# A change to a kernel

A Trainium2 kernel in Tile for eight cores. Each change is traced through the code before it is run; then its result is given, and at the end why.

## The inputs

From the reference program:

~~~python
kernel_name = 'mk_flamingo_gated_d2_seqx_r4_914268'
~~~

The reference program's inputs, by name, type and shape, before any split over the cores:

~~~text
x: bfloat16 [8, 512, 256]
ctx_1024: bfloat16 [8, 1601, 256]
g_xattn: bfloat16 [2]
g_ffn: bfloat16 [2]
L0_xattn_Wv: bfloat16 [256, 256]
L0_xattn_Wk: bfloat16 [256, 256]
L0_xattn_Wq: bfloat16 [256, 256]
L0_xattn_Wo: bfloat16 [256, 256]
L0_xattn_bo: bfloat16 [256]
L0_ffn_Wr: bfloat16 [256, 4]
L0_ffn_br: bfloat16 [4]
L0_ffn_We1: bfloat16 [4, 256, 1024]
L0_ffn_be1: bfloat16 [4, 1024]
L0_ffn_We2: bfloat16 [4, 1024, 256]
L0_ffn_be2: bfloat16 [4, 256]
L1_xattn_Q_weight: bfloat16 [256, 256]
L1_xattn_K_weight: bfloat16 [256, 256]
L1_xattn_V_weight: bfloat16 [256, 256]
L1_xattn_Q_A: bfloat16 [16, 256]
L1_xattn_Q_B: bfloat16 [256, 16]
L1_xattn_K_A: bfloat16 [16, 256]
L1_xattn_K_B: bfloat16 [256, 16]
L1_xattn_V_A: bfloat16 [16, 256]
L1_xattn_V_B: bfloat16 [256, 16]
L1_xattn_O_weight: bfloat16 [256, 256]
L1_ffn_gamma: bfloat16 [256]
L1_ffn_beta: bfloat16 [256]
L1_ffn_w_q: bfloat16 [2048, 256]
L1_ffn_keys: bfloat16 [8, 64, 2, 128]
L1_ffn_key_in: bfloat16 [4096, 256]
L1_ffn_key_out: bfloat16 [4096, 256]
~~~

## The kernel

This version passes the check below.

~~~python
from contextlib import ExitStack
import ml_dtypes
import numpy as np
import concourse.bass as bass
import concourse.tile as tile
from concourse import mybir
from concourse.kernels.custom_comms.mesh import tile_mesh_allgather_device
F32 = mybir.dt.float32
BF = mybir.dt.bfloat16
I32 = mybir.dt.int32
ALU = mybir.AluOpType
ACTF = mybir.ActivationFunctionType
AX = mybir.AxisListType
P = 128
S = 512
D = 256
NK = 1601
KT = 13
KLAST = NK - 12 * P
H = 16
NB = 4
LN_EPS = 1e-5
GROUPS = [list(range(8))]
SAFE = 60.0
SLOT_NS = 900
CH = [(0, 512), (512, 512), (1024, 512), (1536, NK - 1536)]
def input_shard_spec():
    ax = ("core_a", "core_b", "hbm")
    return {"x": (ax, None, None), "ctx_1024": (ax, None, None)}
def kernel(tc, ins, outs):
    nc = tc.nc
    V, A, G, T = nc.vector, nc.scalar, nc.gpsimd, nc.tensor
    out = outs[0]
    def kn(kt):
        return P if kt < 12 else KLAST
    def inline(arr, name):
        return nc.inline_tensor(arr, name=name)[:, :]
    with ExitStack() as top:
        const = top.enter_context(tc.sbuf_pool(name="const", bufs=1))
        small = top.enter_context(tc.sbuf_pool(name="small", bufs=4))
        def ctile(shape, dt, name, pool=const):
            return pool.tile(shape, dt, name=name, tag=name)
        ident = ctile([P, P], BF, "ident")
        nc.sync.dma_start(out=ident[:], in_=inline(np.eye(P).astype(ml_dtypes.bfloat16), "c_ident"))
        x_sb = ctile([P, 4, D], BF, "x_sb")
        nc.scalar.dma_start(out=x_sb[:], in_=ins["x"][0, :, :].rearrange("(t p) d -> p t d", p=P))
        x3 = ctile([P, 4, D], F32, "x3")
        xT3 = ctile([P, 2, S], BF, "xT3")
        bst = ctile([P, 2, NB, 6], F32, "bst")
        key_inT = ctile([P, 2, 32, P], BF, "key_inT")
        Wc = ctile([P, 2, 1024], BF, "Wc")
        cols = ctile([P, 36], F32, "cols")
        th = ctile([P, 4], F32, "th")
        neghalf = ctile([P, 4], F32, "neghalf")
        G.memset(neghalf[:], -0.5)
        onesrow = ctile([P, P], BF, "onesrow")
        zz = ctile([P, 512], BF, "zz")
        G.memset(zz[:], 0.0)
        with ExitStack() as ph1:
            w1 = ph1.enter_context(tc.sbuf_pool(name="w1", bufs=1))
            st0 = ph1.enter_context(tc.sbuf_pool(name="st0", bufs=1))
            def load_w(key, eng, pool=w1):
                t = ctile([P, 2, D], BF, "raw_" + key, pool)
                eng.dma_start(out=t[:], in_=ins[key][:, :].rearrange("(c p) d -> p c d", p=P))
                return t
            ctx = ctile([P, KT, D], BF, "ctx", st0)
            wk = load_w("L0_xattn_Wk", nc.scalar, st0)
            for k0 in (0, 4, 8):
                nc.sync.dma_start(out=ctx[:, k0 : k0 + 4, :], in_=ins["ctx_1024"][0, k0 * P : (k0 + 4) * P, :].rearrange("(t p) d -> p t d", p=P))
            wq = load_w("L0_xattn_Wq", nc.scalar, st0)
            nc.sync.dma_start(out=ctx[0:KLAST, 12, :], in_=ins["ctx_1024"][0, 12 * P : NK, :])
            wv = load_w("L0_xattn_Wv", nc.scalar, st0)
            gts = ctile([P, 4], BF, "gts")
            nc.scalar.dma_start(out=gts[:, 0:2], in_=ins["g_xattn"][:].partition_broadcast(P))
            nc.scalar.dma_start(out=gts[:, 2:4], in_=ins["g_ffn"][:].partition_broadcast(P))
            aug_np = np.zeros((P, 1), np.float32)
            aug_np[16::32] = 1.0
            aug = ctile([P, 1], F32, "aug")
            nc.sync.dma_start(out=aug[:], in_=inline(aug_np, "c_aug"))
            gm_np = np.zeros((P, 4), np.float32)
            for g in range(4):
                gm_np[32 * g : 32 * g + 32, g] = 1.0
            gmask = ctile([P, 4], F32, "gmask")
            nc.sync.dma_start(out=gmask[:], in_=inline(gm_np, "c_gm"))
            onesf = ctile([P, 1], F32, "onesf")
            G.memset(onesf[:], 1.0)
            wo = load_w("L0_xattn_Wo", nc.sync)
            rows = ctile([36, P], BF, "rows", w1)
            nc.sync.dma_start(out=rows[0:32], in_=ins["L0_ffn_be1"][:, :].rearrange("e (c p) -> (e c) p", p=P))
            nc.sync.dma_start(out=rows[32:34], in_=ins["L1_ffn_gamma"][:].rearrange("(c p) -> c p", p=P))
            nc.sync.dma_start(out=rows[34:36], in_=ins["L1_ffn_beta"][:].rearrange("(c p) -> c p", p=P))
            kys = ctile([P, 8, P], BF, "kys", w1)
            nc.sync.dma_start(out=kys[:], in_=ins["L1_ffn_keys"][:, :, :, :].rearrange("h k p d -> h (k p) d").transpose([1, 0, 2]))
            Wr = ctile([P, 2, 4], BF, "Wr", w1)
            nc.sync.dma_start(out=Wr[:], in_=ins["L0_ffn_Wr"][:, :].rearrange("(c p) e -> p c e", p=P))
            br = ctile([P, 4], BF, "br", w1)
            nc.sync.dma_start(out=br[:], in_=ins["L0_ffn_br"][:].partition_broadcast(P))
            iota4 = ctile([P, 4], F32, "iota4")
            nc.sync.dma_start(out=iota4[:], in_=inline(np.tile(np.arange(4, dtype=np.float32), (P, 1)), "c_iota4"))
            Ow = load_w("L1_xattn_O_weight", nc.sync)
            Vw = load_w("L1_xattn_V_weight", nc.sync)
            Qw = load_w("L1_xattn_Q_weight", nc.sync)
            Kw = load_w("L1_xattn_K_weight", nc.sync)
            loraB, loraA = {}, {}
            for nm in ("V", "Q", "K"):
                b = ctile([P, 2, 16], BF, "lb" + nm, w1)
                nc.sync.dma_start(out=b[:], in_=ins[f"L1_xattn_{nm}_B"][:, :].rearrange("(c p) r -> p c r", p=P))
                a = ctile([16, D], BF, "la" + nm, w1)
                nc.sync.dma_start(out=a[:], in_=ins[f"L1_xattn_{nm}_A"][:, :])
                loraB[nm], loraA[nm] = b, a
            be2 = ctile([1, 4, D], BF, "be2", w1)
            nc.sync.dma_start(out=be2[:], in_=ins["L0_ffn_be2"][:, :].unsqueeze(0))
            cb = ctile([P, 4, D], BF, "cb", w1)
            G.memset(cb[:], 0.0)
            colb = ctile([P, 32], BF, "colb", w1)
            ncol = ctile([P, 32], BF, "ncol", w1)
            bo = ctile([P, D], BF, "bo", w1)
            nc.sync.dma_start(out=bo[:], in_=ins["L0_xattn_bo"][:].partition_broadcast(P))
            xb = ctile([P, 4, D], F32, "xb", w1)
            We1 = ctile([P, 4, 2, 1024], BF, "We1", w1)
            We2 = ctile([P, 4, 8, D], BF, "We2", w1)
            for e in range(4):
                nc.sync.dma_start(out=We1[:, e], in_=ins["L0_ffn_We1"][e].rearrange("(c p) f -> p c f", p=P))
                nc.sync.dma_start(out=We2[:, e], in_=ins["L0_ffn_We2"][e].rearrange("(c p) d -> p c d", p=P))
            wkT = ctile([P, 2, H, 32], BF, "wkT", st0)
            wqT = ctile([P, 2, H, 32], BF, "wqT", st0)
            wvT = ctile([P, 2, D], BF, "wvT", st0)
            woT = ctile([P, 2, D], BF, "woT", w1)
            OwT = ctile([P, 2, D], BF, "OwT", w1)
            vv = ctile([P, KT, H, 32], BF, "vv", w1)
            V.memset(wkT[:], 0.0)
            V.memset(wqT[:], 0.0)
            ctxT = ctile([P, 2, NK], BF, "ctxT", w1)
            qT = ctile([P, 4, S], BF, "qT", w1)
            kT = ctile([P, 4, NK], BF, "kT", w1)
            xnT = ctile([P, 2, S], BF, "xnT", st0)
            Aw = ctile([P, 2, D], BF, "Aw", w1)
            Bw = ctile([P, 2, D], BF, "Bw", w1)
            vp = ctile([P, KT, D], BF, "vp", w1)
            def stats(src, mv):
                st = small.tile([P, 6], F32, name="ln_st", tag="ln_st")
                V.bn_stats(out=st[:], in_=src)
                V.bn_aggr(out=mv, in_=st[:])
            def rstd(mv, n):
                ve = small.tile([P, n], F32, name="ln_ve", tag=f"ln_ve{n}")
                V.tensor_scalar(out=ve[:].unsqueeze(2), in0=mv, scalar1=LN_EPS, scalar2=None, op0=ALU.add)
                rs = small.tile([P, n], F32, name="ln_rs", tag=f"ln_rs{n}")
                G.tensor_tensor(out=rs[:], in0=ve[:], in1=neghalf[:, 0:n], op=ALU.pow)
                return rs
            def layernorm(src, dst):
                mv = small.tile([P, 1, 2], F32, name="ln_mv", tag="ln_mv")
                stats(src, mv[:, 0, :])
                rs = rstd(mv[:, :, 1:2], 1)
                V.tensor_scalar(out=dst, in0=src, scalar1=mv[:, 0, 0:1], scalar2=rs[:], op0=ALU.subtract, op1=ALU.mult)
            def tview(tp):
                return tp.rearrange("p (dc oc) q -> p dc (oc q)", oc=2)
            big = ph1.enter_context(tc.sbuf_pool(name="big", bufs=2))
            ps_s = ph1.enter_context(tc.psum_pool(name="ps_s", bufs=2))
            ps_a = ph1.enter_context(tc.psum_pool(name="ps_a", bufs=1))
            ps_m = ph1.enter_context(tc.psum_pool(name="ps_m", bufs=3))
            ph1.enter_context(tc.manual_schedule(engines={mybir.EngineType.PE, mybir.EngineType.Activation}))
            def mm_ps():
                return ps_m.tile([P, 512], F32, name="mm", tag="mm")
            def tr_ps():
                return ps_m.tile([P, 8, P], BF, name="mmt", tag="mm")
            def sc_ps():
                return ps_s.tile([P, 2, 512], F32, name="sc", tag="sc")
            def acopy(out, in_):
                A.copy(out=out, in_=in_)
            def vcopy(out, in_):
                V.tensor_copy(out=out, in_=in_)
            def transpose_to(dst, src):
                tp = tr_ps()
                for c in range(2):
                    T.transpose(out=tp[:, c, :], in_=src[:, c * P : (c + 1) * P], identity=ident[:])
                V.tensor_copy(out=dst, in_=tp[:, 0:2, :])
            def wtrans(src):
                tp = tr_ps()
                for dc in range(2):
                    for oc in range(2):
                        T.transpose(out=tp[:, dc * 2 + oc, :], in_=src[:, oc, dc * P : (dc + 1) * P], identity=ident[:])
                return tp[:, 0:4, :]
            def padded(dst, tp, copy):
                for dc in range(2):
                    copy(out=dst[:, dc, :, 0:16], in_=tp[:, 2 * dc : 2 * dc + 2, :].rearrange("p o (h j) -> p (o h) j", j=16))
            xn4 = st0.tile([P, 4, D], BF, name="xn4")
            layernorm(x_sb[:, 0, :], xn4[:, 0, :])
            for k0 in range(0, KT, 4):
                G.memset(vv[:, k0 : min(k0 + 4, KT), :, 16:32], 0.0)
                G.memset(vv[:, k0 : min(k0 + 4, KT), :, 16:17], 1.0)
            G.memset(onesrow[:], 0.0)
            G.memset(onesrow[0:1, :], 1.0)
            def warm(n):
                wt = mm_ps()
                for _ in range(n):
                    T.matmul(out=wt[:], lhsT=zz[:, 0:P], rhs=zz[:], start=True, stop=True)
            warm(13)
            def ctx_t(ci, copy):
                tp = tr_ps()
                for i, kt in enumerate(range(4 * ci, min(4 * ci + 4, KT))):
                    for c in range(2):
                        T.transpose(out=tp[:, c * 4 + i, 0 : kn(kt)], in_=ctx[0 : kn(kt), kt, c * P : (c + 1) * P], identity=ident[0 : kn(kt), 0 : kn(kt)])
                c0, n = CH[ci]
                copy(ctxT[:, :, c0 : c0 + n], tp.rearrange("p (c i) q -> p c (i q)", c=2)[:, :, 0:n])
            def k_mm(o, Gi, ci):
                c0, n = CH[ci]
                for c in range(2):
                    T.matmul(out=o, lhsT=wkT[:, c, 4 * Gi : 4 * Gi + 4, :].rearrange("p g j -> p (g j)"), rhs=ctxT[:, c, c0 : c0 + n], start=c == 0, stop=c == 1)
            def k_ev_v(out, in_):
                V.tensor_scalar(out=out, in0=in_, scalar1=aug[:], scalar2=None, op0=ALU.add)
            def k_ev_a(out, in_):
                A.activation(out=out, in_=in_, func=ACTF.Identity, bias=aug[:])
            padded(wkT, wtrans(wk), acopy)
            ctx_t(0, vcopy)
            padded(wqT, wtrans(wq), acopy)
            transpose_to(xnT[:, :, 0:P], xn4[:, 0, :])
            for pr in range(2):
                pk = sc_ps()
                for k in range(2):
                    k_mm(pk[:, k, :], 2 * pr + k, 0)
                    (k_ev_a if k else k_ev_v)(kT[:, 2 * pr + k, 0:512], pk[:, k, :])
            pq = mm_ps()
            for Gi in range(4):
                for c in range(2):
                    T.matmul(out=pq[:, Gi * P : (Gi + 1) * P], lhsT=wqT[:, c, 4 * Gi : 4 * Gi + 4, :].rearrange("p g j -> p (g j)"), rhs=xnT[:, c, 0:P], start=c == 0, stop=c == 1)
            vcopy(qT[:, :, 0:P], pq[:].rearrange("p (g q) -> p g q", q=P))
            def q_rest(part):
                if part == 0:
                    mv3 = small.tile([P, 3, 2], F32, name="mv3", tag="mv3", bufs=1)
                    for t in range(1, 4):
                        stats(x_sb[:, t, :], mv3[:, t - 1, :])
                    rs3 = rstd(mv3[:, :, 1:2], 3)
                    for t in range(1, 4):
                        V.tensor_scalar(out=xn4[:, t, :], in0=x_sb[:, t, :], scalar1=mv3[:, t - 1, 0:1], scalar2=rs3[:, t - 1 : t], op0=ALU.subtract, op1=ALU.mult)
                elif part == 1:
                    tq = tr_ps()
                    for t in range(1, 4):
                        for c in range(2):
                            T.transpose(out=tq[:, c * 4 + t, :], in_=xn4[:, t, c * P : (c + 1) * P], identity=ident[:])
                    vcopy(xnT[:].rearrange("p c (t q) -> p c t q", q=P)[:, :, 1:4, :], tq[:].rearrange("p (c t) q -> p c t q", c=2)[:, :, 1:4, :])
                else:
                    for Gi in (0, 1) if part == 2 else (2, 3):
                        pq = mm_ps()
                        for c in range(2):
                            T.matmul(out=pq[:, 0:384], lhsT=wqT[:, c, 4 * Gi : 4 * Gi + 4, :].rearrange("p g j -> p (g j)"), rhs=xnT[:, c, P:S], start=c == 0, stop=c == 1)
                        vcopy(qT[:, Gi, P:S], pq[:, 0:384])
            kq = ctile([P, 2, 4], F32, "kq", w1)
            kc = ctile([P, 4, 4], F32, "kc", w1)
            flag = ctile([1, 1], I32, "flag", w1)
            def v_mm(k0):
                pv = mm_ps()
                k1 = min(k0 + 2, KT)
                for kt in range(k0, k1):
                    for c in range(2):
                        T.matmul(out=pv[0 : kn(kt), 256 * (kt - k0) : 256 * (kt - k0) + 256], lhsT=ctxT[:, c, kt * P : kt * P + kn(kt)], rhs=wvT[:, c, :], start=c == 0, stop=c == 1)
                n = kn(k1 - 1)
                V.tensor_copy(out=vv[0:n, k0:k1, :, 0:16], in_=pv[0:n, 0 : 256 * (k1 - k0)].rearrange("p (k h j) -> p k h j", h=H, j=16))
            def k_pair(ci, pr):
                for k in range(2):
                    pk = mm_ps()
                    k_mm(pk[:], 2 * pr + k, ci)
                    c0, n = CH[ci]
                    k_ev_v(kT[:, 2 * pr + k, c0 : c0 + n], pk[:])
            def k_last():
                pk = mm_ps()
                c0, n = CH[3]
                for Gi in range(4):
                    k_mm(pk[:, 128 * Gi : 128 * Gi + n], Gi, 3)
                k_ev_v(kT[:, :, c0 : c0 + n], pk.rearrange("p (g q) -> p g q", g=4)[:, :, 0:n])
            def k_absmax(ci):
                c0, n = CH[ci]
                V.tensor_reduce(out=kc[:, :, ci], in_=kT[:, :, c0 : c0 + n], axis=AX.X, op=ALU.max, apply_absolute_value=True)
            def guard_flag():
                V.tensor_reduce(out=kq[:, 0, :], in_=kc[:], axis=AX.X, op=ALU.max)
                pr4 = ctile([P, 4], F32, "pr4", w1)
                V.tensor_tensor(out=pr4[:], in0=kq[:, 0, :], in1=kq[:, 1, :], op=ALU.mult)
                pr16 = ctile([P, 4, 4], F32, "pr16", w1)
                V.tensor_tensor(out=pr16[:], in0=pr4[:].unsqueeze(2).to_broadcast([P, 4, 4]), in1=gmask[:].unsqueeze(1).to_broadcast([P, 4, 4]), op=ALU.mult)
                return pr16
            def guard_flag2(pr16):
                pg = mm_ps()
                T.matmul(out=pg[0:1, 0:16], lhsT=onesf[:], rhs=pr16[:].rearrange("p a b -> p (a b)"), start=True, stop=True)
                bmax = ctile([1, 1], F32, "bmax", w1)
                V.tensor_reduce(out=bmax[:], in_=pg[0:1, 0:16], axis=AX.X, op=ALU.max)
                V.tensor_scalar(out=flag[:], in0=bmax[:], scalar1=float(SAFE * 16.0), scalar2=None, op0=ALU.is_gt)
            def setup1():
                ctx_t(1, vcopy)
                vcopy(wvT[:].rearrange("p c (o q) -> p c o q", o=2), wtrans(wv).rearrange("p (dc oc) q -> p dc oc q", oc=2))
                yield
                k_pair(1, 0)
                v_mm(0)
                yield
                k_pair(1, 1)
                v_mm(2)
                yield
                ctx_t(2, vcopy)
                A.activation(out=th[:], in_=gts[:], func=ACTF.Tanh)
                yield
                k_pair(2, 0)
                v_mm(4)
                q_rest(0)
                yield
                k_pair(2, 1)
                v_mm(6)
                yield
                ctx_t(3, vcopy)
                q_rest(1)
                yield
                k_last()
                v_mm(8)
                k_absmax(0)
                yield
                v_mm(10)
                q_rest(2)
                yield
                q_rest(3)
                v_mm(12)
                k_absmax(1)
                yield
                k_absmax(2)
                k_absmax(3)
                V.tensor_reduce(out=kq[:, 1, :], in_=qT[:], axis=AX.X, op=ALU.max, apply_absolute_value=True)
                pr16 = guard_flag()
                yield
                yield
                guard_flag2(pr16)
                yield
            def fallback():
                for t in range(4):
                    mx = small.tile([P, H, 4], F32, name="mx", tag="mx", bufs=1)
                    for Gi in range(4):
                        for g in range(4):
                            for ci, (c0, n) in enumerate(CH):
                                pm = mm_ps()
                                T.matmul(out=pm[:, 0:n], lhsT=qT[32 * g : 32 * g + 17, Gi, t * P : (t + 1) * P], rhs=kT[32 * g : 32 * g + 17, Gi, c0 : c0 + n], start=True, stop=True, tile_position=(32 * g, 0))
                                V.tensor_reduce(out=mx[:, Gi * 4 + g, ci : ci + 1], in_=pm[:, 0:n], axis=AX.X, op=ALU.max)
                    mh = small.tile([P, H], F32, name="mh", tag="mh", bufs=1)
                    V.tensor_reduce(out=mh[:], in_=mx[:], axis=AX.X, op=ALU.max, negate=True)
                    mz = st0.tile([P, 4, 4, 32], BF, name="mz", tag="mz", bufs=1)
                    V.memset(mz[:], 0.0)
                    V.tensor_copy(out=mz[:, :, :, 16], in_=mh[:].rearrange("p (G g) -> p G g", g=4))
                    tp = tr_ps()
                    for Gi in range(4):
                        T.transpose(out=tp[:, Gi, :], in_=mz[:, Gi].rearrange("p g j -> p (g j)"), identity=ident[:])
                    V.tensor_tensor(out=qT[:, :, t * P : (t + 1) * P], in0=qT[:, :, t * P : (t + 1) * P], in1=tp[:, 0:4, :], op=ALU.add)
            def setup2():
                tp = tr_ps()
                T.transpose(out=tp[:, 0, 0:36], in_=rows[:], identity=ident[0:36, 0:36])
                V.tensor_copy(out=cols[:], in_=tp[:, 0, 0:36])
                yield 200
                V.tensor_copy(out=colb[:], in_=cols[:, 0:32])
                V.tensor_scalar(out=ncol[:], in0=cols[:, 0:32], scalar1=-1.0, scalar2=None, op0=ALU.mult)
                V.tensor_copy(out=woT[:], in_=tview(wtrans(wo)))
                for t in range(4):
                    V.scalar_tensor_tensor(out=xb[:, t, :], in0=bo[:], scalar=th[:, 0:1], in1=x_sb[:, t, :], op0=ALU.mult, op1=ALU.add)
                yield 300
                for e2 in range(2):
                    pc = mm_ps()
                    for k in range(2):
                        e = 2 * e2 + k
                        for f in range(8):
                            T.matmul(out=pc[0:1, k * D : (k + 1) * D], lhsT=colb[:, e * 8 + f : e * 8 + f + 1], rhs=We2[:, e, f, :], start=f == 0, stop=f == 7)
                    V.tensor_tensor(out=cb[0:1, 2 * e2 : 2 * e2 + 2, :].rearrange("p e d -> p (e d)"), in0=pc[0:1, :], in1=be2[:, 2 * e2 : 2 * e2 + 2, :].rearrange("p e d -> p (e d)"), op=ALU.add)
                    yield 1700
                V.tensor_copy(out=OwT[:], in_=tview(wtrans(Ow)))
                yield 300
                eff = {}
                for nm, raw in (("V", Vw), ("Q", Qw), ("K", Kw)):
                    tp = tr_ps()
                    for c in range(2):
                        T.transpose(out=tp[0:16, c, :], in_=loraB[nm][:, c, :], identity=ident[:])
                    bT = w1.tile([16, 2, P], BF, name="bT" + nm)
                    V.tensor_copy(out=bT[:], in_=tp[0:16, 0:2, :])
                    yield 200
                    e = ctile([P, 2, D], BF, "eff" + nm, w1)
                    pe = mm_ps()
                    for c in range(2):
                        T.matmul(out=pe[:, c * D : (c + 1) * D], lhsT=bT[:, c, :], rhs=loraA[nm][:], start=True, stop=True)
                    V.tensor_tensor(out=e[:], in0=raw[:], in1=pe[:].rearrange("p (c d) -> p c d", c=2), op=ALU.add)
                    eff[nm] = e
                    yield 250
                for dst, l, r, scl in ((Bw, eff["V"], OwT, 1.0), (Aw, eff["Q"], eff["K"], 1.0 / 16.0)):
                    pe = mm_ps()
                    for dc in range(2):
                        for c in range(2):
                            T.matmul(out=pe[:, dc * D : (dc + 1) * D], lhsT=l[:, c, dc * P : (dc + 1) * P], rhs=r[:, c, :], start=c == 0, stop=c == 1)
                    V.tensor_scalar(out=dst[:].rearrange("p c d -> p (c d)"), in0=pe[:], scalar1=scl, scalar2=None, op0=ALU.mult)
                    yield 450
                for kt in range(KT):
                    if kt % 2 == 0:
                        pe = mm_ps()
                    for c in range(2):
                        T.matmul(out=pe[0 : kn(kt), 256 * (kt % 2) : 256 * (kt % 2) + D], lhsT=ctxT[:, c, kt * P : kt * P + kn(kt)], rhs=Bw[:, c, :], start=c == 0, stop=c == 1)
                    if kt % 2 == 1 or kt == 12:
                        k0 = kt - kt % 2
                        V.tensor_copy(out=vp[0 : kn(kt), k0 : kt + 1, :], in_=pe[0 : kn(kt), 0 : 256 * (kt - k0 + 1)].rearrange("p (k d) -> p k d", d=D))
                        yield 450
            def setup3():
                for l0 in range(0, 32, 4):
                    kin = big.tile([P, 4, D], BF, name="kin", tag="kin", bufs=3)
                    nc.sync.dma_start(out=kin[:], in_=ins["L1_ffn_key_in"][:, :].rearrange("(p l) d -> p l d", l=32)[:, l0 : l0 + 4, :])
                    yield 0
                    tp = tr_ps()
                    for c in range(2):
                        for i in range(4):
                            T.transpose(out=tp[:, c * 4 + i, :], in_=kin[:, i, c * P : (c + 1) * P], identity=ident[:])
                    V.tensor_copy(out=key_inT[:, :, l0 : l0 + 4, :], in_=tp.rearrange("p (c i) q -> p c i q", c=2))
                    yield 500
                tp = tr_ps()
                for h in range(8):
                    T.transpose(out=tp[:, h, :], in_=kys[:, h, :], identity=ident[:])
                kysT = ctile([P, 8, P], BF, "kysT", w1)
                V.tensor_copy(out=kysT[:], in_=tp[:])
                k4 = kysT[:].rearrange("p h (k two) -> p h k two", two=2)
                yield 500
                for half in range(2):
                    wqp = big.tile([P, 8, D], BF, name="wqp", tag="wqp", bufs=1)
                    nc.sync.dma_start(out=wqp[:], in_=ins["L1_ffn_w_q"][half * 1024 : half * 1024 + 1024, :].rearrange("(b p) d -> p b d", p=P))
                    for dc in range(2):
                        pe = mm_ps()
                        for h in range(8):
                            T.matmul(out=pe[:, h * 64 : (h + 1) * 64], lhsT=wqp[:, h, dc * P : (dc + 1) * P], rhs=k4[:, h, :, half], start=True, stop=True)
                        V.tensor_copy(out=Wc[:, dc, half * 512 : (half + 1) * 512], in_=pe[:])
                        yield 500
            def rest(b, acc):
                oT = big.tile([P, 512], BF, name="oT", tag="oT")
                V.tensor_copy(out=oT[:], in_=acc[:])
                yield 0
                tp = tr_ps()
                for Gi in range(4):
                    T.transpose(out=tp[:, Gi, :], in_=oT[:, Gi * P : (Gi + 1) * P], identity=ident[:])
                t4 = tp[:, 0:4, :].rearrange("p G (g j) -> p (G g) j", j=32)
                rc = small.tile([P, H], F32, name="rc", tag="rc")
                V.reciprocal(out=rc[:], in_=t4[:, :, 16])
                at = big.tile([P, D], BF, name="at", tag="at")
                V.tensor_tensor(out=at[:].rearrange("p (h j) -> p h j", j=16), in0=t4[:, :, 0:16], in1=rc[:].unsqueeze(2).to_broadcast([P, H, 16]), op=ALU.mult)
                yield 220
                aT = big.tile([P, 2, P], BF, name="aT", tag="aT")
                transpose_to(aT[:], at[:])
                yield 120
                x1 = big.tile([P, D], F32, name="x1", tag="x1")
                x2 = big.tile([P, D], F32, name="x2", tag="x2")
                xT1 = big.tile([P, 2, P], BF, name="xT1", tag="xT1")
                xT2 = big.tile([P, 2, P], BF, name="xT2", tag="xT2")
                po = mm_ps()
                for c in range(2):
                    T.matmul(out=po[:, 0:D], lhsT=aT[:, c, :], rhs=woT[:, c, :], start=c == 0, stop=c == 1)
                V.scalar_tensor_tensor(out=x1[:], in0=po[:, 0:D], scalar=th[:, 0:1], in1=xb[:, b, :], op0=ALU.mult, op1=ALU.add)
                xn = big.tile([P, D], BF, name="xn", tag="xn")
                layernorm(x1[:], xn[:])
                yield 450
                yield 0
                transpose_to(xT1[:], xn[:])
                yield 150
                pl = mm_ps()
                for c in range(2):
                    T.matmul(out=pl[:, 0:4], lhsT=xT1[:, c, :], rhs=Wr[:, c, :], start=c == 0, stop=c == 1)
                lg = small.tile([P, 8], F32, name="lg", tag="lg")
                G.memset(lg[:], -3.0e38)
                V.tensor_tensor(out=lg[:, 0:4], in0=pl[:, 0:4], in1=br[:], op=ALU.add)
                m8 = small.tile([P, 8], F32, name="m8", tag="m8")
                V.max(out=m8[:], in_=lg[:])
                i8 = small.tile([P, 8], mybir.dt.uint32, name="i8", tag="i8")
                V.max_index(out=i8[:], in_max=m8[:], in_values=lg[:])
                ixf = small.tile([P, 1], F32, name="ixf", tag="ixf")
                V.tensor_copy(out=ixf[:], in_=i8[:, 0:1])
                mk = big.tile([P, 4], F32, name="mk", tag="mk")
                V.tensor_scalar(out=mk[:], in0=iota4[:], scalar1=ixf[:], scalar2=th[:, 2:3], op0=ALU.is_equal, op1=ALU.mult)
                def up(e, hf, h1):
                    ph = mm_ps()
                    for f in range(4):
                        for c in range(2):
                            T.matmul(out=ph[:, f * P : (f + 1) * P], lhsT=We1[:, e, c, (hf * 4 + f) * P : (hf * 4 + f + 1) * P], rhs=xT1[:, c, :], start=c == 0, stop=c == 1)
                    k = e * 8 + hf * 4
                    V.tensor_tensor(
                        out=h1[:, hf * 4 : hf * 4 + 4, :], in0=ph[:].rearrange("p (f q) -> p f q", f=4),
                        in1=ncol[:, k : k + 4].unsqueeze(2).to_broadcast([P, 4, P]), op=ALU.max,
                    )
                def down(e, h1):
                    po = mm_ps()
                    T.matmul(out=po[:, 0:D], lhsT=onesrow[:], rhs=cb[:, e, :], start=True, stop=False)
                    for f in range(8):
                        T.matmul(out=po[:, 0:D], lhsT=h1[:, f, :], rhs=We2[:, e, f, :], start=False, stop=f == 7)
                    V.scalar_tensor_tensor(out=x2[:], in0=po[:, 0:D], scalar=mk[:, e : e + 1], in1=(x1 if e == 0 else x2)[:], op0=ALU.mult, op1=ALU.add)
                prev = None
                for e in range(4):
                    h1 = big.tile([P, 8, P], BF, name="h1", tag="h1", bufs=3)
                    up(e, 0, h1)
                    yield 500
                    up(e, 1, h1)
                    yield 500
                    if prev is not None:
                        down(*prev)
                        yield 950
                    prev = (e, h1)
                down(*prev)
                xn = big.tile([P, D], BF, name="xn", tag="xn")
                layernorm(x2[:], xn[:])
                yield 950
                yield 0
                transpose_to(xT2[:], xn[:])
                yield 150
                tT = big.tile([P, 2, P], BF, name="tT", tag="tT")
                pe = mm_ps()
                for dc in range(2):
                    for c in range(2):
                        T.matmul(out=pe[:, dc * P : (dc + 1) * P], lhsT=Aw[:, c, dc * P : (dc + 1) * P], rhs=xT2[:, c, :], start=c == 0, stop=c == 1)
                V.tensor_copy(out=tT[:].rearrange("p c q -> p (c q)"), in_=pe[:, 0:256])
                yield 250
                m4 = small.tile([P, 4], F32, name="m4", tag="m4")
                s1 = big.tile([P, NK], F32, name="s1", tag="s1", bufs=1)
                for ci, (c0, n) in enumerate(CH):
                    pe = mm_ps()
                    for c in range(2):
                        T.matmul(out=pe[:, 0:n], lhsT=tT[:, c, :], rhs=ctxT[:, c, c0 : c0 + n], start=c == 0, stop=c == 1)
                    V.tensor_scalar(out=s1[:, c0 : c0 + n], in0=pe[:, 0:n], scalar1=1.0, scalar2=None, op0=ALU.mult, op1=ALU.max, accum_out=m4[:, ci : ci + 1])
                    if ci % 2:
                        yield 600
                nm = small.tile([P, 1], F32, name="nm", tag="nm")
                V.tensor_reduce(out=nm[:], in_=m4[:], axis=AX.X, op=ALU.max, negate=True)
                yield 0
                p1 = big.tile([P, NK], BF, name="p1", tag="p1", bufs=1)
                den = small.tile([P, 1], F32, name="den", tag="den")
                A.activation(out=p1[:], in_=s1[:], func=ACTF.Exp, bias=nm[:], accum_out=den[:])
                rd = small.tile([P, 1], F32, name="rd", tag="rd")
                V.reciprocal(out=rd[:], in_=den[:])
                V.tensor_scalar(out=rd[:], in0=rd[:], scalar1=th[:, 1:2], scalar2=None, op0=ALU.mult)
                yield 0
                yield 0
                p1T = big.tile([P, KT, P], BF, name="p1T", tag="p1T", bufs=1)
                for k0, k1 in ((0, 8), (8, 13)):
                    tp = tr_ps()
                    for kt in range(k0, k1):
                        T.transpose(out=tp[0 : kn(kt), kt - k0, :], in_=p1[:, kt * P : kt * P + kn(kt)], identity=ident[:])
                    if k1 == 8:
                        V.tensor_copy(out=p1T[:, 0:8, :], in_=tp[:])
                    else:
                        V.tensor_copy(out=p1T[:, 8:12, :], in_=tp[:, 0:4, :])
                        V.tensor_copy(out=p1T[0:KLAST, 12, :], in_=tp[0:KLAST, 4, :])
                    yield 500
                po = mm_ps()
                for kt in range(KT):
                    T.matmul(out=po[:, 0:D], lhsT=p1T[0 : kn(kt), kt, :], rhs=vp[0 : kn(kt), kt, :], start=kt == 0, stop=kt == KT - 1)
                    if kt == 6:
                        yield 750
                V.scalar_tensor_tensor(out=x3[:, b, :], in0=po[:, 0:D], scalar=rd[:], in1=x2[:], op0=ALU.mult, op1=ALU.add)
                xn = big.tile([P, D], BF, name="xn", tag="xn")
                layernorm(x3[:, b, :], xn[:])
                yield 750
                yield 0
                transpose_to(xT3[:, :, b * P : (b + 1) * P], xn[:])
                for c in range(2):
                    V.bn_stats(out=bst[:, c, b, :], in_=xT3[:, c, b * P : (b + 1) * P])
            active = []
            def slot(budget=SLOT_NS):
                order = list(active)
                while budget > 0 and order:
                    g = order.pop(0)
                    c = next(g, None)
                    if c is None:
                        active.remove(g)
                    else:
                        budget -= c
                if len(active) > 1:
                    active.append(active.pop(0))
            pend = []
            accs = {}
            def av(b, kt, pts):
                if kt == 0 and b not in accs:
                    accs[b] = ps_a.tile([P, 512], F32, name="acc", tag="acc")
                acc = accs[b]
                n = kn(kt)
                for j in range(4):
                    for g in range(4):
                        T.matmul(
                            out=acc[32 * g : 32 * g + 32, j * P : (j + 1) * P],
                            lhsT=vv[0:n, kt, 4 * j + g, :], rhs=pts[g // 2][0:n, g % 2, j, :],
                            start=kt == 0 and j == 0, stop=kt == KT - 1, tile_position=(0, 32 * g), skip_group_check=True,
                        )
                if kt == KT - 1 and b > 0:
                    active.append(rest(b, acc))
            def scores(b, kt, u):
                n = kn(kt)
                sc = sc_ps()
                for j in range(4):
                    for k in range(2):
                        g = 2 * u + k
                        T.matmul(
                            out=sc[0:n, k, j * P : (j + 1) * P],
                            lhsT=kT[32 * g : 32 * g + 17, j, kt * P : kt * P + n],
                            rhs=qT[32 * g : 32 * g + 17, j, b * P : (b + 1) * P],
                            start=True, stop=True, tile_position=(32 * g, 0),
                        )
                pt = big.tile([P, 2, 4, P], BF, name="pt", tag="pt", bufs=6)
                A.activation(out=pt[0:n], in_=sc[0:n].rearrange("p k (j q) -> p k j q", q=P), func=ACTF.Exp, scale=1.0 / 16.0)
                return pt
            s1gen = setup1()
            for b in range(NB):
                for kt in range(KT):
                    if b == 0 and kt == KT - 1:
                        for _ in s1gen:
                            pass
                        fv = nc.values_load(flag[0:1, 0:1], min_val=0, max_val=1)
                        tc.mark_branch_hint_location("fb", hint="LikelyTaken")
                    p0 = scores(b, kt, 0)
                    if len(pend) >= 2:
                        av(*pend.pop(0))
                    p1_ = scores(b, kt, 1)
                    pend.append((b, kt, (p0, p1_)))
                    if b == 0:
                        next(s1gen, None)
                        if kt == 8:
                            active.append(setup2())
                    slot()
                if b == 0:
                    while pend:
                        av(*pend.pop(0))
                    with tc.If(fv != 0, label="fb"):
                        fallback()
                        for kt in range(KT):
                            av(0, kt, (scores(0, kt, 0), scores(0, kt, 1)))
                    active.append(rest(0, accs[0]))
            while pend:
                av(*pend.pop(0))
            active.append(setup3())
            while active:
                slot()
        with ExitStack() as ph2:
            t1 = ph2.enter_context(tc.sbuf_pool(name="t1", bufs=1))
            tb = ph2.enter_context(tc.sbuf_pool(name="tb", bufs=2))
            ps_w = ph2.enter_context(tc.psum_pool(name="ps_w", bufs=2))
            ps_2 = ph2.enter_context(tc.psum_pool(name="ps_2", bufs=1))
            ps_m = ph2.enter_context(tc.psum_pool(name="ps_m2", bufs=2))
            key_out = t1.tile([P, 32, D], BF, name="key_out")
            nc.sync.dma_start(out=key_out[:], in_=ins["L1_ffn_key_out"][:, :].rearrange("(p l) d -> p l d", l=32))
            idx64 = t1.tile([P, 16, 64], I32, name="idx64")
            G.iota(idx64[:], pattern=[[0, 16], [1, 64]], base=0, channel_multiplier=0)
            iohi = t1.tile([P, P, 2], BF, name="iohi")
            G.iota(iohi[:], pattern=[[1, P], [0, 2]], base=0, channel_multiplier=0, allow_small_or_imprecise_dtypes=True)
            mine = t1.tile([P, 4], F32, name="mine")
            for c in range(2):
                V.bn_aggr(out=mine[:, 2 * c : 2 * c + 2], in_=bst[:, c].rearrange("p b s -> p (b s)"))
            sqm = t1.tile([P, 2], F32, name="sqm")
            mv2 = mine[:].rearrange("p (c s) -> p c s", s=2)
            V.tensor_tensor(out=sqm[:], in0=mv2[:, :, 0], in1=mv2[:, :, 0], op=ALU.mult)
            V.tensor_tensor(out=mv2[:, :, 1], in0=mv2[:, :, 1], in1=sqm[:], op=ALU.add)
            every = t1.tile([P, 8, 4], F32, name="every")
            tile_mesh_allgather_device(tc, every[:], mine[:], "R p f -> S p R f", replica_groups=GROUPS)
            tot = t1.tile([P, 2, 2], F32, name="tot")
            V.tensor_reduce(out=tot[:].rearrange("p c s -> p (c s)"), in_=every[:].rearrange("p r f -> p f r"), axis=AX.X, op=ALU.add)
            V.tensor_scalar(out=tot[:], in0=tot[:], scalar1=0.125, scalar2=None, op0=ALU.mult)
            var = t1.tile([P, 2], F32, name="var")
            V.tensor_tensor(out=var[:], in0=tot[:, :, 0], in1=tot[:, :, 0], op=ALU.mult)
            V.tensor_tensor(out=var[:], in0=tot[:, :, 1], in1=var[:], op=ALU.subtract)
            V.tensor_scalar(out=var[:], in0=var[:], scalar1=0.0, scalar2=1e-5, op0=ALU.max, op1=ALU.add)
            rst = t1.tile([P, 2], F32, name="rst")
            G.tensor_tensor(out=rst[:], in0=var[:], in1=neghalf[:, 0:2], op=ALU.pow)
            sc_a = t1.tile([P, 2], F32, name="sc_a")
            sc_b = t1.tile([P, 2], F32, name="sc_b")
            V.tensor_tensor(out=sc_a[:], in0=rst[:], in1=cols[:, 32:34], op=ALU.mult)
            V.tensor_tensor(out=sc_b[:], in0=tot[:, :, 0], in1=sc_a[:], op=ALU.mult)
            V.tensor_tensor(out=sc_b[:], in0=cols[:, 34:36], in1=sc_b[:], op=ALU.subtract)
            xbn = t1.tile([P, 2, S], BF, name="xbn")
            for c in range(2):
                V.tensor_scalar(out=xbn[:, c, :], in0=xT3[:, c, :], scalar1=sc_a[:, c : c + 1], scalar2=sc_b[:, c : c + 1], op0=ALU.mult, op1=ALU.add)
            gl = t1.tile([P, 32, S], BF, name="gl")
            for lo in range(32):
                po = ps_m.tile([P, 512], F32, name="mm2", tag="mm2")
                for c in range(2):
                    T.matmul(out=po[:], lhsT=key_inT[:, c, lo, :], rhs=xT3[:, c, :], start=c == 0, stop=c == 1)
                A.activation(out=gl[:, lo, :], in_=po[:], func=ACTF.Gelu)
            outt = t1.tile([P, 4, D], BF, name="outt")
            for pair in range(2):
                eT = tb.tile([P, 3, P], BF, name="eT", tag="eT")
                for half in range(2):
                    t = pair * 2 + half
                    sp = ps_2.tile([P, 1024], F32, name="sim", tag="sim")
                    for n in range(2):
                        for c in range(2):
                            T.matmul(out=sp[:, n * 512 : (n + 1) * 512], lhsT=xbn[:, c, t * P : (t + 1) * P], rhs=Wc[:, c, n * 512 : (n + 1) * 512], start=c == 0, stop=c == 1)
                    emb = tb.tile([P, 16, 64], I32, name="emb", tag="emb")
                    V.scalar_tensor_tensor(out=emb[:].rearrange("p a b -> p (a b)"), in0=sp[:].bitcast(I32), scalar=-64, in1=idx64[:].rearrange("p a b -> p (a b)"), op0=ALU.bitwise_and, op1=ALU.bitwise_or)
                    tops = tb.tile([P, 16, 8], F32, name="tops", tag="tops")
                    for i in range(16):
                        V.max(out=tops[:, i, :], in_=emb[:, i, :].bitcast(F32))
                    ti = tb.tile([P, 2, 8, 8], I32, name="ti", tag="ti")
                    tf = tops[:].rearrange("p (s h) a -> p s h a", s=2)
                    tI = tops[:].bitcast(I32).rearrange("p (s h) a -> p s h a", s=2)
                    V.tensor_scalar(out=ti[:, 0], in0=tI[:, 0], scalar1=63, scalar2=6, op0=ALU.bitwise_and, op1=ALU.logical_shift_left)
                    V.tensor_scalar(out=ti[:, 1], in0=tI[:, 1], scalar1=63, scalar2=None, op0=ALU.bitwise_and)
                    cs = tb.tile([P, 8, 28], F32, name="cs", tag="cs")
                    ci = tb.tile([P, 8, 28], I32, name="ci", tag="ci")
                    for (src, dst, op) in ((tf, cs, ALU.add), (ti, ci, ALU.bitwise_or)):
                        V.tensor_tensor(
                            out=dst[:, :, 0:16].rearrange("p h (a b) -> p h a b", b=8),
                            in0=src[:, 0, :, 0:2].unsqueeze(3).to_broadcast([P, 8, 2, 8]),
                            in1=src[:, 1].unsqueeze(2).to_broadcast([P, 8, 2, 8]), op=op,
                        )
                        V.tensor_tensor(
                            out=dst[:, :, 16:28].rearrange("p h (a b) -> p h a b", b=2),
                            in0=src[:, 0, :, 2:8].unsqueeze(3).to_broadcast([P, 8, 6, 2]),
                            in1=src[:, 1, :, 0:2].unsqueeze(2).to_broadcast([P, 8, 6, 2]), op=op,
                        )
                    ce = tb.tile([P, 8, 28], I32, name="ce", tag="ce")
                    V.scalar_tensor_tensor(out=ce[:].rearrange("p h a -> p (h a)"), in0=cs[:].bitcast(I32).rearrange("p h a -> p (h a)"), scalar=-4096, in1=ci[:].rearrange("p h a -> p (h a)"), op0=ALU.bitwise_and, op1=ALU.bitwise_or)
                    t2 = tb.tile([P, 8, 8], F32, name="t2", tag="t2")
                    for h in range(8):
                        V.max(out=t2[:, h, :], in_=ce[:, h, :].bitcast(F32))
                    ei = tb.tile([P, 2, 64], I32, name="ei", tag="ei")
                    t2i = t2[:].bitcast(I32).rearrange("p h r -> p (h r)")
                    V.tensor_scalar(out=ei[:, 0, :], in0=t2i, scalar1=5, scalar2=127, op0=ALU.logical_shift_right, op1=ALU.bitwise_and)
                    V.tensor_scalar(out=ei[:, 1, :], in0=t2i, scalar1=31, scalar2=None, op0=ALU.bitwise_and)
                    eb = tb.tile([P, 3, 64], BF, name="eb", tag="eb")
                    V.tensor_copy(out=eb[:, 0:2, :], in_=ei[:])
                    dd = tb.tile([P, 8, 8], F32, name="dd", tag="dd")
                    V.tensor_tensor(out=dd[:], in0=t2[:], in1=t2[:, :, 0:1].to_broadcast([P, 8, 8]), op=ALU.subtract)
                    A.activation(out=dd[:], in_=dd[:], func=ACTF.Exp)
                    sm = tb.tile([P, 8], F32, name="sm", tag="sm")
                    V.tensor_reduce(out=sm[:], in_=dd[:], axis=AX.X, op=ALU.add)
                    V.reciprocal(out=sm[:], in_=sm[:])
                    V.tensor_tensor(out=eb[:, 2, :].rearrange("p (h r) -> p h r", r=8), in0=dd[:], in1=sm[:].unsqueeze(2).to_broadcast([P, 8, 8]), op=ALU.mult)
                    tp = ps_m.tile([P, 8, P], BF, name="mm2t", tag="mm2")
                    for j in range(3):
                        T.transpose(out=tp[64 * half : 64 * half + 64, j, :], in_=eb[:, j, :], identity=ident[:])
                    V.tensor_copy(out=eT[64 * half : 64 * half + 64], in_=tp[64 * half : 64 * half + 64, 0:3, :])
                oi = t1.tile([P, 64, P, 2], BF, name="oi", tag="oi")
                oj = t1.tile([P, 64, 32, 2], BF, name="oj", tag="oj")
                hi2 = eT[:, 0, :].rearrange("p (g t) -> p g t", t=2)
                lo2 = eT[:, 1, :].rearrange("p (g t) -> p g t", t=2)
                w2 = eT[:, 2, :].rearrange("p (g t) -> p g t", t=2)
                cc = t1.tile([P, 2, 32, P], BF, name="cc", tag="cc")
                for g0 in range(0, 64, 16):
                    gs = slice(g0, g0 + 16)
                    V.tensor_tensor(out=oj[:, gs], in0=iohi[:, 0:32, :].unsqueeze(1).to_broadcast([P, 16, 32, 2]), in1=lo2[:, gs].unsqueeze(2).to_broadcast([P, 16, 32, 2]), op=ALU.is_equal)
                    V.tensor_tensor(out=oj[:, gs], in0=oj[:, gs], in1=w2[:, gs].unsqueeze(2).to_broadcast([P, 16, 32, 2]), op=ALU.mult)
                    V.tensor_tensor(out=oi[:, gs], in0=iohi[:].unsqueeze(1).to_broadcast([P, 16, P, 2]), in1=hi2[:, gs].unsqueeze(2).to_broadcast([P, 16, P, 2]), op=ALU.is_equal)
                for k in range(8):
                    wp = ps_w.tile([P, 2, 16, 32], F32, name="wp", tag="wp")
                    for i in range(16):
                        tg, t2_ = (k * 16 + i) // 2, i % 2
                        for half in range(2):
                            T.matmul(out=wp[:, half, i, :], lhsT=oi[64 * half : 64 * half + 64, tg, :, t2_], rhs=oj[64 * half : 64 * half + 64, tg, :, t2_], start=True, stop=True, tile_position=(64 * half, 0))
                    V.tensor_tensor(
                        out=cc[:, :, :, k * 16 : (k + 1) * 16],
                        in0=wp[:].rearrange("p s t l -> p s l t"),
                        in1=gl[:, :, pair * 256 : pair * 256 + 256].rearrange("p l (s t) -> p s l t", s=2)[:, :, :, k * 16 : (k + 1) * 16],
                        op=ALU.mult,
                    )
                for half in range(2):
                    t = pair * 2 + half
                    py = ps_m.tile([P, 512], F32, name="mm2", tag="mm2")
                    for lo in range(32):
                        T.matmul(out=py[:, 0:D], lhsT=cc[:, half, lo, :], rhs=key_out[:, lo, :], start=lo == 0, stop=lo == 31)
                    V.scalar_tensor_tensor(out=outt[:, t, :], in0=py[:, 0:D], scalar=th[:, 3:4], in1=x3[:, t, :], op0=ALU.mult, op1=ALU.add)
            allo = t1.tile([P, 8, 4 * D], BF, name="allo")
            tile_mesh_allgather_device(tc, allo[:], outt[:].rearrange("p t d -> p (t d)"), "R p f -> S p R f", replica_groups=GROUPS)
            for r in range(8):
                eng = nc.sync if r % 2 else nc.scalar
                eng.dma_start(out=out[r, :, :].rearrange("(t p) d -> p t d", p=P), in_=allo[:, r, :].rearrange("p (t d) -> p t d", d=D))
~~~

## The check

Each version is built for the chip and then run in the instruction-level simulator with its race detector on. The run must end, and the outputs must be finite and agree with the reference within bounds. A version can fail by a data race, a semaphore race, a deadlock, NaN or inf, wrong values, a read of memory that it has not written, or a refusal by the build. The simulator fills memory that was never written with NaN and refuses most reads of bytes that still belong to an earlier tile. Tile gives a tile its slot at its first write; tiles of one tag take their slots in the order in which the code first writes them, while other ready work may be reordered; a deadlock over slots is found when the kernel is built.

## Change 1, to the kernel above

~~~diff
--- before.py
+++ after.py
@@ -54,7 +54,7 @@
         neghalf = ctile([P, 4], F32, "neghalf")
         G.memset(neghalf[:], -0.5)
         onesrow = ctile([P, P], BF, "onesrow")
-        zz = ctile([P, 512], BF, "zz")
+        zz = ctile([P, P], BF, "zz")
         G.memset(zz[:], 0.0)
         with ExitStack() as ph1:
             w1 = ph1.enter_context(tc.sbuf_pool(name="w1", bufs=1))
@@ -193,7 +193,7 @@
             def warm(n):
                 wt = mm_ps()
                 for _ in range(n):
-                    T.matmul(out=wt[:], lhsT=zz[:, 0:P], rhs=zz[:], start=True, stop=True)
+                    T.matmul(out=wt[:], lhsT=zz[:], rhs=zz[:].unsqueeze(1).to_broadcast([P, 4, P]), start=True, stop=True)
             warm(13)
             def ctx_t(ci, copy):
                 tp = tr_ps()
@@ -397,7 +397,7 @@
                         yield 450
             def setup3():
                 for l0 in range(0, 32, 4):
-                    kin = big.tile([P, 4, D], BF, name="kin", tag="kin", bufs=3)
+                    kin = big.tile([P, 4, D], BF, name="kin", tag="kin", bufs=2)
                     nc.sync.dma_start(out=kin[:], in_=ins["L1_ffn_key_in"][:, :].rearrange("(p l) d -> p l d", l=32)[:, l0 : l0 + 4, :])
                     yield 0
                     tp = tr_ps()
@@ -413,15 +413,16 @@
                 V.tensor_copy(out=kysT[:], in_=tp[:])
                 k4 = kysT[:].rearrange("p h (k two) -> p h k two", two=2)
                 yield 500
-                for half in range(2):
-                    wqp = big.tile([P, 8, D], BF, name="wqp", tag="wqp", bufs=1)
-                    nc.sync.dma_start(out=wqp[:], in_=ins["L1_ffn_w_q"][half * 1024 : half * 1024 + 1024, :].rearrange("(b p) d -> p b d", p=P))
+                for half in range(4):
+                    wqp = big.tile([P, 4, D], BF, name="wqp", tag="wqp", bufs=1)
+                    nc.sync.dma_start(out=wqp[:], in_=ins["L1_ffn_w_q"][half * 512 : half * 512 + 512, :].rearrange("(b p) d -> p b d", p=P))
+                    yield 0
                     for dc in range(2):
                         pe = mm_ps()
-                        for h in range(8):
-                            T.matmul(out=pe[:, h * 64 : (h + 1) * 64], lhsT=wqp[:, h, dc * P : (dc + 1) * P], rhs=k4[:, h, :, half], start=True, stop=True)
-                        V.tensor_copy(out=Wc[:, dc, half * 512 : (half + 1) * 512], in_=pe[:])
-                        yield 500
+                        for h in range(4):
+                            T.matmul(out=pe[:, h * 64 : (h + 1) * 64], lhsT=wqp[:, h, dc * P : (dc + 1) * P], rhs=k4[:, 4 * (half % 2) + h, :, half // 2], start=True, stop=True)
+                        V.tensor_copy(out=Wc[:, dc, half * 256 : (half + 1) * 256], in_=pe[:, 0:256])
+                        yield 250
             def rest(b, acc):
                 oT = big.tile([P, 512], BF, name="oT", tag="oT")
                 V.tensor_copy(out=oT[:], in_=acc[:])
@@ -574,7 +575,7 @@
                     for g in range(4):
                         T.matmul(
                             out=acc[32 * g : 32 * g + 32, j * P : (j + 1) * P],
-                            lhsT=vv[0:n, kt, 4 * j + g, :], rhs=pts[g // 2][0:n, g % 2, j, :],
+                            lhsT=vv[0:n, kt, 4 * j + g, :], rhs=pts[j // 2][0:n, j % 2, g, :],
                             start=kt == 0 and j == 0, stop=kt == KT - 1, tile_position=(0, 32 * g), skip_group_check=True,
                         )
                 if kt == KT - 1 and b > 0:
@@ -582,18 +583,18 @@
             def scores(b, kt, u):
                 n = kn(kt)
                 sc = sc_ps()
-                for j in range(4):
-                    for k in range(2):
-                        g = 2 * u + k
-                        T.matmul(
-                            out=sc[0:n, k, j * P : (j + 1) * P],
-                            lhsT=kT[32 * g : 32 * g + 17, j, kt * P : kt * P + n],
-                            rhs=qT[32 * g : 32 * g + 17, j, b * P : (b + 1) * P],
-                            start=True, stop=True, tile_position=(32 * g, 0),
-                        )
-                pt = big.tile([P, 2, 4, P], BF, name="pt", tag="pt", bufs=6)
-                A.activation(out=pt[0:n], in_=sc[0:n].rearrange("p k (j q) -> p k j q", q=P), func=ACTF.Exp, scale=1.0 / 16.0)
+                for k in range(2):
+                    T.matmul(out=sc[0:n, k, :], lhsT=kT[:, 2 * u + k, kt * P : kt * P + n], rhs=qbd[b][:, 2 * u + k, :], start=True, stop=True)
+                pt = big.tile([P, 2, 4, P], BF, name="pt", tag="pt", bufs=4)
+                A.activation(out=pt[0:n], in_=sc[0:n].rearrange("p k (g q) -> p k g q", q=P), func=ACTF.Exp, scale=1.0 / 16.0)
                 return pt
+            qbd = {}
+            def build_qbd(b):
+                if b not in qbd:
+                    qbd[b] = big.tile([P, 4, 512], BF, name="qbd", tag="qbd", bufs=2)
+                for g in range(4):
+                    V.tensor_scalar(out=qbd[b][:, :, g * P : (g + 1) * P], in0=qT[:, :, b * P : (b + 1) * P], scalar1=gmask[:, g : g + 1], scalar2=None, op0=ALU.mult)
+            build_qbd(0)
             s1gen = setup1()
             for b in range(NB):
                 for kt in range(KT):
@@ -602,21 +603,26 @@
                             pass
                         fv = nc.values_load(flag[0:1, 0:1], min_val=0, max_val=1)
                         tc.mark_branch_hint_location("fb", hint="LikelyTaken")
+                        build_qbd(1)
+                    elif kt == 6 and 1 <= b < NB - 1:
+                        build_qbd(b + 1)
                     p0 = scores(b, kt, 0)
-                    if len(pend) >= 2:
-                        av(*pend.pop(0))
-                    p1_ = scores(b, kt, 1)
-                    pend.append((b, kt, (p0, p1_)))
                     if b == 0:
                         next(s1gen, None)
                         if kt == 8:
                             active.append(setup2())
                     slot()
+                    p1_ = scores(b, kt, 1)
+                    if pend:
+                        av(*pend.pop(0))
+                    pend.append((b, kt, (p0, p1_)))
                 if b == 0:
                     while pend:
                         av(*pend.pop(0))
                     with tc.If(fv != 0, label="fb"):
                         fallback()
+                        build_qbd(0)
+                        build_qbd(1)
                         for kt in range(KT):
                             av(0, kt, (scores(0, kt, 0), scores(0, kt, 1)))
                     active.append(rest(0, accs[0]))
~~~

### Trace

Step 1. Hunks in order.
- `zz` shrinks from [P,512] to [P,P]; `warm` reads it through a 0-step view [P,4,P] into `wt[:]` (one bank).
- `kin` goes from 3 to 2 bufs.
- `wqp` becomes [P,4,D] with four trips; `k4` and `Wc` indices change, and yields are added.
- `av` reads `pts[j // 2][.., j % 2, g, :]`.
- `scores` uses two 128-row matmuls over `qbd`; `pt` goes from 6 to 4 bufs.
- `build_qbd` is added, tag `qbd`, 2 bufs, called before `setup1`, at b=0 kt=12, at kt=6 of b=1 and 2, and in the `If`.
- The main loop moves the generators and `slot()` between the two scores, and `av` lags by one.

Step 2. `warm`. The lhsT is [128,128], and the rhs has 4·128 = 512 elements for 512 output columns, one bank. All of `zz` is written by `G.memset(zz[:], 0.0)`. A source that repeats bytes is only a read, and an operand is a start plus step/count pairs, so step 0 can be encoded. The output view is 2-D and the rhs 3-D with equal counts; no printed line shows whether the builder compares dims rather than counts. The values are zeros and nothing reads `wt`. A small residue stays here.

Step 3. Space in bytes per partition. Added: `qbd` 4·512·2 = 4096, times 2 = 8192. Removed: `pt` 2·2048 = 4096, `kin` 2048, `wqp` 2048, `zz` 768, in total 8960. The net is -768, so the kernel needs less than before. PSUM pools are unchanged: 4 + 1 + 3 banks.

Step 4. `Wc` columns. Old block B = 8·half + h held rows B·128, key `k4[:, h, :, half]`, column half·512 + h·64. New trip 0: rows 0..511, heads 0..3, key half 0, columns 0..255. Trip 1: rows 512.., heads 4..7, key half 0, columns 256..511. Trip 3: rows 1536.., heads 4..7, key half 1, columns 768..1023, where the old code has 512 + 4·64 = 768. All 1024 columns are written, with the same contents. `wqp` has one slot; the next DMA is traced after both `dc` matmul groups of the trip before, so the release does not lie behind the request. `kin` i+2 likewise follows the transposes of `kin` i.

Step 5. Does a 128-row contraction pull in rows that 17-row slices avoided? `kT` rows 32g+17..31 come from `wkT` columns left zero by `V.memset(wkT[:], 0.0)`, since `padded` fills 0:16 only; `aug` adds 1.0 at 16::32 alone. `qT` rows 16..31 are zero by the same means with `wqT`. All 128 rows are therefore written and finite. `qbd` block g keeps only rows 32g..32g+31 through `gmask[:, g]`, so column block g of matmul G gives head 4G+g, with exact zeros from the other groups.

Step 6. Layout. `scores(.., u)` puts G = 2u+k in plane k and g in the inner block. For j=3, g=1, `av` reads `pts[1][.., 1, 1, :]`, i.e. G=3, g=1, against `vv[.., 13, :]` = 4·3+1. For j=0, g=3 it reads `pts[0][.., 0, 3, :]` against head 3. The accumulator addresses and the start rule (j==0 once per quadrant at kt==0) are untouched, so later j blocks still find clear bits. Each score matmul writes 512 fp32, exactly one bank, with start=True.

Step 7. `qbd` sources. `build_qbd(0)` reads `qT[:, :, 0:P]`, written by the `vcopy` from `pq` just above. `gmask` is DMA-loaded earlier. `build_qbd(1)` runs after `for _ in s1gen: pass`, so `q_rest(3)` has written columns P..S. Blocks 2 and 3 come later still. The operation has one SBUF tensor, one fp32 [P,1] scalar and a bf16 output, legal on VectorE.

Step 8. `qbd` slots. Block 2 is first written at b=1, kt=6 and takes the slot of block 0, whose last readers (b=0 scores and those in the `If`) are all traced before. Block 3 at b=2, kt=6 takes that of block 1, last read by `scores(1,12,1)`. No release waits behind its requester in the manual PE order.

Step 9. Is the fallback stale? `fallback()` changes row 16 of `qT` for all four blocks. The `If` then rebuilds 0 and 1, the only copies made so far; 2 and 3 are built from the corrected `qT`. `kT` row 16 holds 1.0, so the negated maximum still enters once per head.

Step 10. `pt` with 4 slots. Iteration i: p0_i and p1_i are allocated while p0_{i-1} and p1_{i-1} are live, making four; then `av(i-1)` frees two. At i+1, p0 takes a slot whose reader already sits earlier in PE order. In the `If`, pairs are consumed immediately. There is no cycle.

Step 11. `vv` and `kT` before use, since `av` now lags by one. Trip kt=0 runs step 1 of `setup1`. Trip kt=1 runs `k_pair(1,0); v_mm(0)` and then `av(0,0)`: `vv` 0 and 1 are written first. kt=3: `av(0,2)`, with `v_mm(2)` at kt=2. kt=5: `av(0,4)`, with `v_mm(4)` at kt=4. kt=9: `av(0,8)`, with `v_mm(8)` at kt=7. kt=11: `av(0,10)`, with `v_mm(10)` at kt=8. `av(0,12)` comes after the loop. For `kT`, chunk 1 is complete at kt=2 (needed at 4), chunk 2 at kt=5 (needed at 8), and the last at kt=7 (needed at 12). The margin for `vv` 0 is one call wide, but the moved `next(s1gen, None)` closes it.

Step 12. `acc` has one buffer. Before, `rest(b-1)` was appended in trip (b,1) before `slot()`, and `av(b,0)` ran in trip (b,2) before its slot. Now the append falls in trip (b,0) after `slot()`, and `av(b,0)` in trip (b,1) after `slot()`. One slot call lies between either way, and two lie between `rest(0)` and `av(1,0)`. The generator sequence is the same until `setup3`. Even if that slot skips `rest`, its copy out of `acc` is on VectorE and waits for no later matmul.

Step 13. `sc` slots and ACT order. `scores(.., 1)` of trip i reuses a tile whose Exp is earlier in ACT order. An Exp of `rest` between the two has its inputs traced earlier. `setup3`'s extra yields hold no PSUM tile across a yield.

Step 14. Weighing. No race, stale byte, layout error or slot cycle was found. The riskiest new accesses are the full-row reads of `kT`, closed by the zero-padded `wkT` and by `gmask`, and `av(0,0)` in trip 1, closed by `v_mm(0)` in the preceding `next`. The one residue is the 3-D broadcast rhs in `warm`, which could meet a builder shape check. The forecast is that the version passes.

Verdict before the run: it passes the check (chance of passing: 88 in 100).

### Result

The version passed the check.

## Why change 1 passed

A near version was refused by the build:

~~~text
ValueError: Not enough space for pool "big" with 60.75 kb per partition, max_allocated=0 in MemoryType.SB. There was 53.25 kb per partition left
Pool allocated at kernel.py:181
~~~

From that version to this one (the hunks that bear on the fault; 2 others are left out):

~~~diff
--- before.py
+++ after.py
@@ -398,5 +398,5 @@
             def setup3():
                 for l0 in range(0, 32, 4):
-                    kin = big.tile([P, 4, D], BF, name="kin", tag="kin", bufs=3)
+                    kin = big.tile([P, 4, D], BF, name="kin", tag="kin", bufs=2)
                     nc.sync.dma_start(out=kin[:], in_=ins["L1_ffn_key_in"][:, :].rearrange("(p l) d -> p l d", l=32)[:, l0 : l0 + 4, :])
                     yield 0
@@ -414,13 +414,14 @@
                 k4 = kysT[:].rearrange("p h (k two) -> p h k two", two=2)
                 yield 500
-                for half in range(2):
-                    wqp = big.tile([P, 8, D], BF, name="wqp", tag="wqp", bufs=1)
-                    nc.sync.dma_start(out=wqp[:], in_=ins["L1_ffn_w_q"][half * 1024 : half * 1024 + 1024, :].rearrange("(b p) d -> p b d", p=P))
+                for half in range(4):
+                    wqp = big.tile([P, 4, D], BF, name="wqp", tag="wqp", bufs=1)
+                    nc.sync.dma_start(out=wqp[:], in_=ins["L1_ffn_w_q"][half * 512 : half * 512 + 512, :].rearrange("(b p) d -> p b d", p=P))
+                    yield 0
                     for dc in range(2):
                         pe = mm_ps()
-                        for h in range(8):
-                            T.matmul(out=pe[:, h * 64 : (h + 1) * 64], lhsT=wqp[:, h, dc * P : (dc + 1) * P], rhs=k4[:, h, :, half], start=True, stop=True)
-                        V.tensor_copy(out=Wc[:, dc, half * 512 : (half + 1) * 512], in_=pe[:])
-                        yield 500
+                        for h in range(4):
+                            T.matmul(out=pe[:, h * 64 : (h + 1) * 64], lhsT=wqp[:, h, dc * P : (dc + 1) * P], rhs=k4[:, 4 * (half % 2) + h, :, half // 2], start=True, stop=True)
+                        V.tensor_copy(out=Wc[:, dc, half * 256 : (half + 1) * 256], in_=pe[:, 0:256])
+                        yield 250
             def rest(b, acc):
                 oT = big.tile([P, 512], BF, name="oT", tag="oT")
@@ -585,5 +586,5 @@
                 for k in range(2):
                     T.matmul(out=sc[0:n, k, :], lhsT=kT[:, 2 * u + k, kt * P : kt * P + n], rhs=qbd[b][:, 2 * u + k, :], start=True, stop=True)
-                pt = big.tile([P, 2, 4, P], BF, name="pt", tag="pt", bufs=6)
+                pt = big.tile([P, 2, 4, P], BF, name="pt", tag="pt", bufs=4)
                 A.activation(out=pt[0:n], in_=sc[0:n].rearrange("p k (g q) -> p k g q", q=P), func=ACTF.Exp, scale=1.0 / 16.0)
                 return pt
@@ -607,8 +608,4 @@
                         build_qbd(b + 1)
                     p0 = scores(b, kt, 0)
-                    if len(pend) >= 2:
-                        av(*pend.pop(0))
-                    p1_ = scores(b, kt, 1)
-                    pend.append((b, kt, (p0, p1_)))
                     if b == 0:
                         next(s1gen, None)
@@ -616,4 +613,8 @@
                             active.append(setup2())
                     slot()
+                    p1_ = scores(b, kt, 1)
+                    if pend:
+                        av(*pend.pop(0))
+                    pend.append((b, kt, (p0, p1_)))
                 if b == 0:
                     while pend:
~~~

The easiest place to break was SBUF space: the change adds `qbd`, two slots of 4·512·2 = 4096 bytes, 8192 in all. The near version has `qbd` but keeps `kin` at `bufs=3`, `wqp` as `[P, 8, D]` and `pt` at `bufs=6`. With each tile padded to 32 bytes, its `big` pool sums to 62208 bytes, the message's 60.75 kb, against 53.25 kb (54528 bytes): 7680 too many.

This version takes 4096 bytes from `pt`, 2048 from `kin` and 2048 from `wqp`, so `big` needs 54016 bytes. All three cuts are needed: without the `kin` or the `wqp` cut only 6144 bytes are saved, or 6912 counting the 768 from `zz`.

The loop moved along with the cut of `pt` to four slots. In the near order two pending pairs hold four tiles when `p0 = scores(b, kt, 0)` asks for a fifth, ahead of the `av` that frees a pair. With four slots that tile's Exp would wait for the `av` traced behind it. That `av` does not wait for this Exp, and the PE order puts only the score matmuls into `sc` ahead of it, so the code shows a stall and no cycle (not run). Now `if pend: av(*pend.pop(0))` leaves one pair pending, and `p0` and `p1_` make four.

The space rule comes from the message. The slot sizes come from the code.

On a chip. No chip run of this version is shown, and a pass in the simulator leaves that open.

The trace in hindsight. The forecast was right. Step 3 decided it: 8192 bytes added against 8960 removed is a net -768 over a kernel that already built, and the near version's refusal shows that these removals were the deciding lines. Step 10 closed the companion risk, four `pt` tiles with one pending pair, and step 11 showed that `v_mm(0)` still precedes `av(0,0)` in trip 1. Step 14 ranked the `kT` row reads and `av(0,0)` as the riskiest and passed over space. The doubt left in step 2, whether the builder takes the `[P, 4, P]` broadcast as the rhs of a 2-D output, was open for lack of a printed line, and the pass settles it for the builder.

To carry over. When a change adds a multi-slot tile to a nearly full pool, add up the pool in bytes, and for each `bufs` cut made to pay for it count the tiles live at each allocation in the issue order of the manually scheduled engine.
